# A change to a kernel

A Trainium2 kernel in raw Bass. Each change is traced through the code before it is run; then its result is given, and at the end why.

## The inputs

The reference program's inputs, by name, type and shape:

~~~text
L0_attn_hidden_states: float32 [32, 256, 128]
L0_attn_Wq: float32 [128, 128]
L0_attn_Wk: float32 [128, 128]
L0_attn_Wv: float32 [128, 128]
L0_attn_Wg: float32 [128, 128]
L0_attn_Wo: float32 [128, 128]
L0_attn_lepe_w: float32 [128, 1, 5]
L0_attn_lepe_b: float32 [128]
L0_ffn_W: float32 [128, 128]
L0_ffn_Wp: float32 [32, 128]
L0_ffn_bp: float32 [32]
L0_ffn_sim: float32 [32, 4]
L0_ffn_temp: float32 [1]
L0_ffn_Wd0: float32 [1, 128]
L0_ffn_Wu0: float32 [128, 1]
L0_ffn_Wd1: float32 [2, 128]
L0_ffn_Wu1: float32 [128, 2]
L0_ffn_Wd2: float32 [4, 128]
L0_ffn_Wu2: float32 [128, 4]
L0_ffn_Wd3: float32 [8, 128]
L0_ffn_Wu3: float32 [128, 8]
L1_attn_W: float32 [128, 384]
L1_attn_b: float32 [384]
L1_ffn_w_gate: float32 [16, 128]
L1_ffn_w1_e: float32 [16, 64, 128]
L1_ffn_w3_e: float32 [16, 64, 128]
L1_ffn_w2_e: float32 [16, 128, 64]
L1_ffn_w1_s: float32 [128, 128]
L1_ffn_w3_s: float32 [128, 128]
L1_ffn_w2_s: float32 [128, 128]
~~~

## The kernel

This version passes the check below. Parts that the changes do not touch are left out, as marked.

~~~python
from contextlib import ExitStack
import numpy as np
import concourse.bass as bass
from concourse import mybir
ALU = mybir.AluOpType
ACT = mybir.ActivationFunctionType
AX = mybir.AxisListType
F32 = mybir.dt.float32
F32R = mybir.dt.float32r
BF16 = mybir.dt.bfloat16
P = 128
SEQ = 256
TILES = 4
BLOCK = TILES * P
SEQS = BLOCK // SEQ
HEADS, HD = 8, 16
TAPS = 5
PROJ, RANKS = 32, (1, 2, 4, 8)
RANK_SUM, RANK_PAD = sum(RANKS), 16
SUB = 32
EXPERTS, GROUPS, EF = 16, 4, 64
CHUNKS = EXPERTS * EF // P
UNITS = P // EXPERTS
KV = P + HEADS
LOGITS = PROJ + len(RANKS)
ALLCH = CHUNKS + 1
EPS = 1e-5
CLAMP_MAX = float(np.log(1.0 / 0.01))
A_SCALE = HD ** -0.5
C_SCALE = P ** -0.5
MASKED = -9.0e15
WEIGHT_COLS = {}
CONST_COLS = {}
def _place(table, parts):
    at = 0
# ... lines 36 to 39 left out
N_WEIGHT = _place(WEIGHT_COLS, [("w1", ALLCH * P), ("w3", ALLCH * P), ("qk", 2 * P), ("g", P), ("v", P), ("base", P),
                                ("proj", PROJ), ("logit", len(RANKS)), ("down", RANK_PAD), ("cq", P), ("ck", P),
                                ("cv", P), ("gate", EXPERTS)])
W_LATE, W_SPLIT = WEIGHT_COLS["w3"][1], WEIGHT_COLS["v"][1]
W_SMALL = WEIGHT_COLS["down"][1] - WEIGHT_COLS["proj"][0]
N_CONST = _place(CONST_COLS, [("w2", ALLCH * P), ("sel_exp", CHUNKS * P), ("ident", P), ("wo", P), ("cos", BLOCK),
                              ("sin", BLOCK), ("hmask", P), ("hmask8", HEADS), ("taps", TAPS), ("tapb", 1),
                              ("bp", PROJ), ("bcq", 1), ("bck", 1), ("bcv", P), ("causal", P), ("order", len(RANKS)),
                              ("before", GROUPS * GROUPS), ("temp", 1), ("wp", P), ("sim", len(RANKS)),
                              ("bprep", P), ("ones", P), ("up", P), ("zero", TILES * EXPERTS),
# ... lines 50 to 55 stand in the diff
class Signal:
    def __init__(self, sem, per):
# ... lines 58 to 63 stand in the diff
    return not (isinstance(n, int) and n == 0)
def build(nc, x_dram, weight_dram, whole_dram, out_dram):
    blocks = x_dram.shape[0] // BLOCK
# ... lines 67 to 74 left out
    with ExitStack() as ctx:
        def sb(name, shape, dt=F32):
            return ctx.enter_context(nc.sbuf_tensor(name, shape, dt))
        def sig(name, per=1):
            return Signal(ctx.enter_context(nc.semaphore(name)), per)
        bank = [ctx.enter_context(nc.psum_tensor(f"bank{i}", [P, BLOCK], F32)) for i in range(8)]
        GB, UB, CB, YB = bank[0:4]
        A0, A1 = bank[4:6]
        B0, B1 = bank[6:8]
        w_raw = sb("w_raw", [P, N_WEIGHT])
        w_hi = sb("w_hi", [P, W_SPLIT], F32R)
        w_lo = sb("w_lo", [P, W_SPLIT], F32R)
        whole = sb("whole", [P, N_CONST])
        def hi(name, a=0, b=None):
            lo_, up_ = WEIGHT_COLS[name]
            return w_hi[:, lo_ + a:(up_ if b is None else lo_ + b)]
        def lo(name, a=0, b=None):
            lo_, up_ = WEIGHT_COLS[name]
            return w_lo[:, lo_ + a:(up_ if b is None else lo_ + b)]
        def by_unit(name):
            a, b = WEIGHT_COLS[name]
            return w_raw[:, a:a + CHUNKS * P].rearrange("p (e c r) -> p c e r", e=EXPERTS, r=UNITS)
        def routed(ap):
            return ap[:, 0:CHUNKS * P].rearrange("p (c e r) -> p c e r", e=EXPERTS, r=UNITS)
        def shared(name):
            a, b = WEIGHT_COLS[name]
            return w_raw[:, a + CHUNKS * P:b]
        def const(name, parts=P):
            a, b = CONST_COLS[name]
            return whole[0:parts, a:b]
        ident = const("ident")
        ident_b = sb("ident_b", [P, P], BF16)
        causal_b = sb("causal_b", [P, P], BF16)
        clamp_t = sb("clamp_t", [P, 1])
        escale = sb("escale", [P, 1])
        sim_sq = sb("sim_sq", [PROJ, 4])
        sim_n2 = sb("sim_n2", [PROJ, 4])
# ... lines 112 to 118 stand in the diff
        x0T_lo = sb("x0T_lo", [P, BLOCK], F32R)
        x3T_hi = [sb(f"x3T_hi{i}", [P, BLOCK], F32R) for i in range(2)]
        x3T_lo = [sb(f"x3T_lo{i}", [P, BLOCK], F32R) for i in range(2)]
# ... lines 122 to 125 left out
        v_one = sb("v_one", [P, TILES, KV])
# ... lines 127 to 132 left out
        vT = sb("vT", [P, SEQS, SEQ + 4])
        conv = sb("conv", [P, SEQS, SEQ])
# ... lines 135 to 146 left out
        proj_sq = sb("proj_sq", [P, TILES, PROJ])
# ... lines 148 to 154 stand in the diff
        lg_e = sb("lg_e", [P, TILES, 4])
        lg_sum = sb("lg_sum", [P, TILES])
        lw_max = sb("lw_max", [P, TILES])
        cand = sb("cand", [P, TILES, 4])
        cand_max = sb("cand_max", [P, TILES])
        first = sb("first", [P, TILES, 4])
# ... lines 161 to 171 stand in the diff
        row_sum = sb("row_sum", [P, TILES])
        row_inv = sb("row_inv", [P, TILES])
        probT = sb("probT", [P, SEQS, 3 * P])
# ... lines 175 to 200 left out
        comb = sb("comb", [P, TILES, P])
# ... lines 202 to 210 stand in the diff
        p_qk, p_v, p_g, p_kv = sig("p_qk", 2), sig("p_v"), sig("p_g"), sig("p_kv")
        p_qT, p_vT, p_num = sig("p_qT"), sig("p_vT"), sig("p_num", SEQS)
# ... lines 213 to 219 left out
        v_st = [sig(f"v_st{k}", TILES) for k in range(4)]
        g_ln = [sig(f"g_ln{k}", 10 if k == 0 else 11) for k in range(4)]
# ... lines 222 to 233 stand in the diff
        a_silu, v_gu, v_hid = sig("a_silu", ALLCH), sig("v_gu", ALLCH), sig("v_hid", CHUNKS)
        block = ctx.enter_context(nc.Block())
        @block.sync
        def _(sp):
            nc.sync.dma_start(whole[:, C_LATE:], whole_dram[:, C_LATE:]).then_inc(k_in.sem, 16)
# ... lines 239 to 244 stand in the diff
            for e in range(EXPERTS):
                rows, cols = e * EF % P, a + e * EF // P * P
# ... lines 247 to 266 left out
        def _(pe):
# ... lines 268 to 272 left out
            def tile(ap, t):
                return ap[:, t * P:(t + 1) * P]
            def transpose_tiles(out, src, eye, parts=P):
                for t in range(TILES):
                    last = nc.tensor.transpose(out[0:parts, t * P:(t + 1) * P], src(t), eye)
                return last
            def raw(name, a=0, b=None):
# ... lines 280 to 292 stand in the diff
                    pe.wait_ge(v_mix.sem, v_mix.at(n - 1))
# ... lines 294 to 299 stand in the diff
            def a_qk(n):
                for h, b in ((0, A0), (1, A1)):
# ... lines 302 to 310 left out
            def a_g_(n):
                pe.wait_ge(v_rope.sem, v_rope.at(n, 3))
                mm3(A0[:], hi("g"), lo("g"), x0T_hi[:], x0T_lo[:]).then_inc(p_g.sem, 1)
# ... lines 314 to 319 stand in the diff
                           start=i == 0, stop=i == 1)
                last.then_inc(p_kv.sem, 1)
# ... lines 322 to 338 left out
            def a_out(n):
                pe.wait_ge(g_oT.sem, g_oT.at(n))
                for t in range(TILES):
                    last = mm(tile(A1, t), tile(oT, t), const("wo"), start=True, stop=True)
                last.then_inc(p_y.sem, 1)
# ... lines 344 to 353 stand in the diff
                    last = mm(B0[:, t * w:(t + 1) * w], tile(xT[1], t), w_raw[:, a:b], start=True, stop=True)
# ... lines 355 to 395 stand in the diff
                    last.then_inc(p_pT.sem, 1)
            def c_av(n):
                pe.wait_ge(a_pT.sem, a_pT.at(n))
# ... lines 399 to 411 left out
            def d_cT(n):
# ... lines 413 to 415 left out
                transpose_tiles(CB, lambda t: comb[:, t], ident).then_inc(p_cT.sem, 1)
            def d_hidden(n, odd, c):
# ... lines 418 to 424 stand in the diff
                    pe.wait_ge(a_silu.sem, a_silu.at(n, c))
                w = c * P, (c + 1) * P
                mm3(GB[:], hi("w1", *w), lo("w1", *w), xh[:], xl[:]).then_inc(p_G.sem, 1)
# ... lines 428 to 430 left out
            def d_down(n, c):
# ... lines 432 to 435 left out
                if c == 0 and started(n):
# ... lines 437 to 447 stand in the diff
                if a: a_vT_(i)
                if d: d_hidden(i - 3, 1 - odd, 1)
                if c: c_pT(i - 2)
                if a: a_qk(i)
# ... lines 452 to 463 stand in the diff
                if a: a_num_(i)
# ... lines 465 to 471 left out
                if b: b_up(i - 1)
# ... lines 473 to 478 stand in the diff
                if b: c_xT(i - 1)
# ... lines 480 to 491 left out
        @block.scalar
# ... lines 493 to 514 stand in the diff
                    fn(x2[:, t, :], B1[:, t * P:(t + 1) * P], ACT.Identity, scale=rstd[1][:, t:t + 1],
                       bias=shift[1][:, t:t + 1]).then_inc(a_x2.sem, 1)
# ... lines 517 to 529 left out
            def a_vT_(n):
# ... lines 531 to 535 left out
                fn(neg_mean[:], v_sum[:], ACT.Copy, scale=-1.0 / SEQ).then_inc(a_mean.sem, 1)
                act.wait_ge(a_mean.sem, a_mean.at(n))
                for s in range(SEQS):
# ... lines 539 to 544 stand in the diff
                act.wait_ge(v_b.sem, v_b.at(n, B_LOGITS))
                fn(lg_e[:], lg_s[:], ACT.Exp).then_inc(a_b.sem, 1)
            def b_small(n):
                act.wait_ge(p_small.sem, p_small.at(n))
# ... lines 549 to 569 stand in the diff
                act.wait_ge(g_ln[2].sem, g_ln[2].at(n))
                for t in range(TILES):
                    fn(x3[odd][:, t, :], res[2][:, t, :], ACT.Identity, scale=rstd[2][:, t:t + 1],
                       bias=shift[2][:, t:t + 1]).then_inc(a_x3.sem, 1)
# ... lines 574 to 587 left out
            def d_silu(n, c):
# ... lines 589 to 591 left out
                fn(silu[:, c % 2], GB[:], ACT.Silu).then_inc(a_silu.sem, 1)
            def turn(i, odd):
# ... lines 594 to 599 stand in the diff
                if c: c_pT(i - 2)
                if d: d_silu(i - 3, 1)
                if b: copy_xT(i - 1, 1, B0)
                if b: b_small(i - 1)
# ... lines 604 to 612 stand in the diff
                if c: r_hi(i - 2, odd)
# ... lines 614 to 620 left out
# ... lines 621 to 626 stand in the diff
# ... lines 627 to 631 left out
        def _(dve):
            tt, ts, stt, red = (nc.vector.tensor_tensor, nc.vector.tensor_scalar, nc.vector.scalar_tensor_tensor,
# ... lines 634 to 668 stand in the diff
                return ap.rearrange("p (t d) -> p t d", t=TILES)
            def per_tile(ap, w=4):
                return ap.unsqueeze(2).broadcast_to([P, TILES, w])
            def all_tiles(ap, w=4):
                return ap.unsqueeze(1).broadcast_to([P, TILES, w])
# ... lines 674 to 712 left out
            def a_layer_norm(n):
                dve.wait_ge(g_ln[0].sem, g_ln[0].at(n))
                for t in range(TILES):
                    ts(x1[:, t, :], res[0][:, t, :], mean[0][:, t:t + 1], rstd[0][:, t:t + 1],
                       ALU.subtract, ALU.mult).then_inc(v_x1.sem, 1)
            def a_res(n, half):
# ... lines 719 to 761 stand in the diff
                       ret[:, :, e:e + 1].broadcast_to([P, TILES, k]), ALU.mult).then_inc(v_down.sem, 1)
                    at += k
                dve.wait_ge(v_down.sem, v_down.at(n, len(RANKS)))
# ... lines 765 to 806 left out
                    stt(groups(g_tie[:]), groups(g_diff[:]), 0.0, all_tiles(const("before"), GROUPS * GROUPS),
                        ALU.is_equal, ALU.mult).then_inc(v_r.sem, 1)
# ... lines 809 to 818 left out
            def b_res(n):
                dve.wait_ge(p_up.sem, p_up.at(n))
# ... lines 821 to 833 stand in the diff
                dve.wait_ge(v_rinv.sem, v_rinv.at(n))
                dve.wait_ge(p_av.sem, p_av.at(n))
# ... lines 836 to 887 left out
            def d_res(n, odd):
# ... lines 889 to 891 left out
                tt(res[3][:], x3[odd][:], tiles(YB[:]), ALU.add).then_inc(v_res[3].sem, 1)
# ... lines 893 to 898 stand in the diff
                if b: a_layer_norm(i - 1)
                if e: d_res(i - 4, odd)
# ... lines 901 to 914 stand in the diff
# ... lines 915 to 928 left out
# ... lines 929 to 934 stand in the diff
                if d: d_hid(i - 3, 7)
                if c: r_groups(i - 2, 4)
# ... lines 937 to 943 stand in the diff
# ... lines 944 to 947 left out
# ... lines 948 to 960 stand in the diff
                    tt(qk[:, 2 * h:2 * h + 2, :].rearrange("p t d -> p (t d)"), rope_c[:, h], rope_s[:, h],
                       ALU.add).then_inc(g_qk.sem, 1)
# ... lines 963 to 986 left out
            def b_norm(n):
                pool.wait_ge(v_b.sem, v_b.at(n, B_NORM2))
                tt(proj_rn[:], proj_n2c[:], const("neg_half"), ALU.pow).then_inc(g_b.sem, 1)
# ... lines 990 to 993 left out
            def x3_lo(n, odd):
                pool.wait_ge(a_xT[3].sem, a_xT[3].at(n))
                pool.wait_ge(a_x3h.sem, a_x3h.at(n))
                tt(x3T_lo[odd][:], xT[3][:], x3T_hi[odd][:].bitcast(F32), ALU.subtract).then_inc(g_x3l.sem, 1)
# ... lines 998 to 1003 stand in the diff
# ... lines 1004 to 1029 left out
    c["order"] = np.tile(np.arange(4, 0, -1), (P, 1))
    g = np.arange(GROUPS)
    c["before"] = np.tile((g[None, :] < g[:, None]).reshape(1, -1), (P, 1))
# ... lines 1033 to 1038 left out
        lo, up = CONST_COLS[name]
# ... lines 1040 to 1044 left out
        lo, up = table[name]
# ... lines 1046 to 1055 left out
    down = np.concatenate([moe("w2_e").transpose(0, 2, 1).reshape(EXPERTS * EF, P), moe("w2_s").T], axis=0)
    rows = lambda a: np.repeat(a.reshape(1, -1), P, axis=0)
    up = np.zeros((3, SUB, P), np.float32)
    up[:, 0:RANK_SUM] = np.concatenate([ffn(f"Wu{i}").T for i in range(4)], axis=0)
    up = up.reshape(3 * SUB, P)
# ... lines 1061 to 1066 left out
    whole = _constants()
# ... lines 1068 to 1086 left out
~~~

## The check

Each version is built for the chip and then run in the instruction-level simulator with its race detector on. The run must end, and the outputs must be finite and agree with the reference within bounds. A version can fail by a data race, a semaphore race, a deadlock, NaN or inf, wrong values, a read of memory that it has not written, or a refusal by the build. The simulator fills memory that was never written with NaN and refuses most reads of bytes that still belong to an earlier tile.

## Change 1, to the kernel above

~~~diff
--- before.py
+++ after.py
@@ -50,6 +50,10 @@
                               ("carry", TILES * EXPERTS), ("half", TILES), ("neg_half", TILES), ("quarter", TILES),
                               ("inv_p", TILES), ("eps", TILES)])
 C_LATE = CONST_COLS["sel_exp"][1]
+W_FFN = WEIGHT_COLS["base"][0], WEIGHT_COLS["down"][1]
+W_ATT = WEIGHT_COLS["cq"][0], WEIGHT_COLS["cv"][1]
+THIRD = 16
+HALF = 4 * THIRD
 LATE_LOADS = 2 + EXPERTS
 def n_is(n, least):
     return not isinstance(n, int) or n >= least
@@ -58,6 +62,8 @@
         self.sem, self.per = sem, per
     def at(self, n, k=None):
         return n * self.per + (self.per if k is None else k)
+def opening(i):
+    return isinstance(i, int) and i == 0
 def second(i):
     return isinstance(i, int) and i == 1
 def started(n):
@@ -112,7 +118,6 @@
         sim_rn = sb("sim_rn", [PROJ, 4])
         sim_s = sb("sim_s", [PROJ, 4])
         b_logit = sb("b_logit", [P, LOGITS])
-        bcq_s = sb("bcq_s", [P, 1])
         x_in = sb("x_in", [P, 2, TILES, P])
         xT = [sb(f"x{k}T", [P, BLOCK]) for k in range(4)]
         x0T_hi = sb("x0T_hi", [P, BLOCK], F32R)
@@ -148,7 +153,6 @@
         proj_n2 = sb("proj_n2", [P, TILES])
         proj_n2c = sb("proj_n2c", [P, TILES])
         proj_rn = sb("proj_rn", [P, TILES])
-        proj_b = sb("proj_b", [P, TILES, LOGITS])
         lg = sb("lg", [P, TILES, 4])
         lg_max = sb("lg_max", [P, TILES])
         lg_s = sb("lg_s", [P, TILES, 4])
@@ -161,11 +165,15 @@
         ret = sb("ret", [P, TILES, 4])
         small = sb("small", [P, TILES, W_SMALL])
         down_m = sb("down_m", [P, TILES, RANK_SUM])
-        down_x = sb("down_x", [P, TILES, 3, SUB])
-        downT = sb("downT", [3 * SUB, BLOCK], F32R)
-        up_x = sb("up_x", [3 * SUB, P], F32R)
+        down_x = sb("down_x", [P, TILES, 4, THIRD])
+        downT = sb("downT", [P, BLOCK // 2], F32R)
+        up_raw = sb("up_raw", [P, P])
+        up_h = sb("up_h", [P, P], F32R)
+        up_d = sb("up_d", [P, P])
+        up_part = sb("up_part", [P, 2, P])
+        up_x = sb("up_x", [P, 2, P], F32R)
+        up_m = sb("up_m", [P, 3, 2])
         cqT = sb("cqT", [P, BLOCK])
-        ckT = sb("ckT", [P, BLOCK])
         cv = sb("cv", [P, TILES, P])
         neg_max = sb("neg_max", [P, TILES])
         prob = sb("prob", [P, SEQS, 3 * P])
@@ -202,9 +210,17 @@
         silu = sb("silu", [P, 2, BLOCK])
         gu = sb("gu", [P, 2, BLOCK])
         hid = sb("hid", [P, 2, BLOCK])
+        centre = prob[:].rearrange("p s c -> p (s c)")[:, 0:3 * P]
+        pair_T = probT[:].rearrange("p s c -> p (s c)")[:, 0:2 * P]
         w_in, k_in, late_in, x_st = sig("w_in"), sig("k_in"), sig("late_in"), sig("x_st", 16)
         x_ld = [sig(f"x_ld{i}", 16) for i in range(2)]
-        setup_v, setup_a, setup_p, setup_g = sig("setup_v"), sig("setup_a"), sig("setup_p"), sig("setup_g")
+        up_in = sig("up_in", 6 * 16)
+        s_zero, s_small, s_norm, s_n2, s_pow = sig("s_zero", 4), sig("s_small", 5), sig("s_norm"), sig("s_n2"), sig("s_pow")
+        s_scale, s_sim, s_psim, s_logit = sig("s_scale"), sig("s_sim"), sig("s_psim"), sig("s_logit", 3)
+        s_high, s_low, s_late_h, s_late_l = sig("s_high"), sig("s_low"), sig("s_late_h", 4), sig("s_late_l", 4)
+        s_sum, s_ffn, s_bias, s_psum, s_att = sig("s_sum"), sig("s_ffn", 3), sig("s_bias", 3), sig("s_psum"), sig("s_att")
+        s_tr, s_wT, s_pair, s_pair_a = sig("s_tr"), sig("s_wT"), sig("s_pair"), sig("s_pair_a")
+        s_uph, s_up = sig("s_uph"), sig("s_up", 8)
         p_xT = [sig(f"p_x{k}T") for k in range(4)]
         a_xT = [sig(f"a_x{k}T") for k in range(4)]
         a_x0h, g_x0l, a_x3h, g_x3l = sig("a_x0h"), sig("g_x0l"), sig("a_x3h"), sig("g_x3l")
@@ -222,12 +238,12 @@
         v_x1, a_x2, a_x3 = sig("v_x1", TILES), sig("a_x2", TILES), sig("a_x3", TILES)
         a_x4 = sig("a_x4", TILES)
         p_small, p_dnT, p_up = sig("p_small"), sig("p_dnT"), sig("p_up")
-        B_NORM2, B_LOGITS = 4, 7
-        v_b, g_b, a_b, v_down, a_dnT = sig("v_b", 13), sig("g_b"), sig("a_b"), sig("v_down", len(RANKS) + 2), sig("a_dnT")
+        B_NORM2, B_LOGITS = 3, 6
+        v_b, g_b, a_b, v_down, a_dnT = sig("v_b", 12), sig("g_b"), sig("a_b"), sig("v_down", len(RANKS) + 2), sig("a_dnT")
         a_small = sig("a_small")
-        p_cq, p_ck, p_cv, p_s, p_pT, p_av = sig("p_cq"), sig("p_ck"), sig("p_cv"), sig("p_s", 2), sig("p_pT", 2), sig("p_av")
-        a_cq, a_ck, v_cv, v_max, a_exp, a_pT, v_rinv = (sig("a_cq"), sig("a_ck"), sig("v_cv"), sig("v_max", 4),
-                                                        sig("a_exp", 4), sig("a_pT", 2), sig("v_rinv"))
+        p_cq, p_cv, p_s, p_pT, p_av = sig("p_cq"), sig("p_cv"), sig("p_s", 2), sig("p_pT", 2), sig("p_av")
+        a_cq, a_cv, v_max, a_exp, a_pT, v_rinv = (sig("a_cq"), sig("a_cv"), sig("v_max", 4), sig("a_exp", 4),
+                                                  sig("a_pT", 2), sig("v_rinv"))
         R_MASKED, R_TOP = 13, 17
         p_gate, a_ez, v_r, p_cT = sig("p_gate"), sig("a_ez"), sig("v_r", 29), sig("p_cT")
         p_G, p_U, p_w2 = sig("p_G", ALLCH), sig("p_U", ALLCH), sig("p_w2", ALLCH)
@@ -239,6 +255,12 @@
             nc.sync.dma_start(x_in[:, 0], x_view[0]).then_inc(x_ld[0].sem, 16)
             nc.sync.dma_start(w_raw[:, W_LATE:], weight_dram[:, W_LATE:]).then_inc(w_in.sem, 16)
             nc.sync.dma_start(x_in[:, 1], x_view[1]).then_inc(x_ld[1].sem, 16)
+            a, b = CONST_COLS["up"]
+            sp.wait_ge(s_zero.sem, s_zero.at(0))
+            for u in range(2):
+                for part in range(3):
+                    at = u * HALF + part * THIRD
+                    nc.sync.dma_start(up_raw[at:at + THIRD], whole_dram[part * SUB:part * SUB + THIRD, a:b]).then_inc(up_in.sem, 16)
             nc.sync.dma_start(w_raw[:, 0:W_LATE], weight_dram[:, 0:W_LATE]).then_inc(late_in.sem, 16)
             a, b = CONST_COLS["w2"]
             nc.sync.dma_start(whole[:, a + CHUNKS * P:b], whole_dram[:, a + CHUNKS * P:b]).then_inc(late_in.sem, 16)
@@ -280,13 +302,26 @@
                 first, end = WEIGHT_COLS[name]
                 return w_raw[:, first + a:(end if b is None else first + b)]
             pe.wait_ge(k_in.sem, 16)
-            pe.wait_ge(setup_v.sem, 1)
-            mm(A0[0:PROJ, 0:4], const("ones", PROJ)[:, 0:PROJ], sim_sq[:], start=True, stop=True).then_inc(setup_p.sem, 1)
-            pe.wait_ge(setup_v.sem, 7)
-            mm(A1[:, 0:4], const("wp", PROJ), sim_s[:], start=True, stop=True)
-            mm(B0[:, 0:4], const("bprep", PROJ), sim_s[:], start=True, stop=True).then_inc(setup_p.sem, 1)
-            pe.wait_ge(setup_v.sem, 13)
-            pe.wait_ge(setup_a.sem, 4)
+            def s_norm_():
+                pe.wait_ge(s_small.sem, s_small.at(0))
+                mm(YB[0:PROJ, 0:4], const("ones", PROJ)[:, 0:PROJ], sim_sq[:], start=True, stop=True).then_inc(s_norm.sem, 1)
+            def s_logit_():
+                pe.wait_ge(s_sim.sem, s_sim.at(0))
+                mm(UB[:, 0:4], const("wp", PROJ), sim_s[:], start=True, stop=True)
+                mm(UB[:, 4:8], const("bprep", PROJ), sim_s[:], start=True, stop=True).then_inc(s_psim.sem, 1)
+            def s_ffn_():
+                pe.wait_ge(s_logit.sem, s_logit.at(0))
+                mm(GB[:, 0:W_FFN[1] - W_FFN[0]], const("ones"), w_raw[:, slice(*W_FFN)], start=True, stop=True).then_inc(s_sum.sem, 1)
+            def s_att_():
+                pe.wait_ge(s_bias.sem, s_bias.at(0))
+                mm(CB[:, 0:3 * P], const("ones"), centre, start=True, stop=True).then_inc(s_psum.sem, 1)
+            def s_turn():
+                pe.wait_ge(s_att.sem, s_att.at(0))
+                nc.tensor.transpose(YB[:, 0:P], raw("cq"), ident)
+                nc.tensor.transpose(YB[:, P:2 * P], raw("ck"), ident).then_inc(s_tr.sem, 1)
+            def s_pair_():
+                pe.wait_ge(s_wT.sem, s_wT.at(0))
+                mm(CB[:, 0:P], pair_T[:, 0:P], pair_T[:, P:2 * P], start=True, stop=True).then_inc(s_pair.sem, 1)
             def a_xT_(n, half, load):
                 pe.wait_ge(x_ld[half].sem, x_ld[half].at(load))
                 if started(n):
@@ -294,6 +329,8 @@
                 transpose_tiles(A0, lambda t: x_in[:, half, t], ident).then_inc(p_xT[0].sem, 1)
             def a_vT_(n):
                 pe.wait_ge(g_x0l.sem, g_x0l.at(n))
+                if not started(n):
+                    pe.wait_ge(s_low.sem, s_low.at(0))
                 if started(n):
                     pe.wait_ge(v_res[0].sem, v_res[0].at(n - 1))
                 mm3(A1[:], hi("v"), lo("v"), x0T_hi[:], x0T_lo[:]).then_inc(p_vT.sem, 1)
@@ -314,6 +351,8 @@
             def a_kv(n):
                 pe.wait_ge(g_qk.sem, g_qk.at(n))
                 pe.wait_ge(a_v.sem, a_v.at(n))
+                if not started(n):
+                    pe.wait_ge(s_zero.sem, s_zero.at(0, 2))
                 for s in range(SEQS):
                     for i in range(2):
                         last = mm(A1[:, s * SEQ:s * SEQ + KV], qk[:, 2 * s + i, P:2 * P], v_one[:, 2 * s + i, :],
@@ -344,10 +383,12 @@
             def b_xT(n):
                 pe.wait_ge(v_x1.sem, v_x1.at(n))
                 if started(n):
-                    pe.wait_ge(a_pT.sem, a_pT.at(n - 1, 1))
+                    pe.wait_ge(a_pT.sem, a_pT.at(n - 1))
                 transpose_tiles(B0, lambda t: x1[:, t], ident).then_inc(p_xT[1].sem, 1)
             def b_small(n):
                 pe.wait_ge(a_xT[1].sem, a_xT[1].at(n))
+                if not started(n):
+                    pe.wait_ge(s_ffn.sem, s_ffn.at(0))
                 a, b = WEIGHT_COLS["proj"][0], WEIGHT_COLS["down"][1]
                 w = b - a
                 for t in range(TILES):
@@ -355,41 +396,47 @@
                 last.then_inc(p_small.sem, 1)
             def b_dnT(n):
                 pe.wait_ge(v_down.sem, v_down.at(n))
-                transpose_tiles(B0, lambda t: down_x[:, t].rearrange("p a r -> p (a r)"), ident, parts=3 * SUB).then_inc(p_dnT.sem, 1)
+                for i in range(2):
+                    last = nc.tensor.transpose(tile(B0, i), down_x[:, 2 * i:2 * i + 2].rearrange("p t a r -> p (t a r)"), ident)
+                last.then_inc(p_dnT.sem, 1)
             def b_up(n):
                 pe.wait_ge(a_dnT.sem, a_dnT.at(n))
                 if started(n):
                     pe.wait_ge(a_ez.sem, a_ez.at(n - 1))
+                else:
+                    pe.wait_ge(s_up.sem, s_up.at(0))
                 for t in range(TILES):
                     mm(tile(B1, t), tile(xT[1], t), raw("base"), start=True, stop=False)
-                    last = mm(tile(B1, t), tile(downT, t), up_x[:], start=False, stop=True)
+                    last = mm(tile(B1, t), tile(downT, t // 2), up_x[:, t % 2], start=False, stop=True)
                 last.then_inc(p_up.sem, 1)
             def c_xT(n):
                 pe.wait_ge(a_x2.sem, a_x2.at(n))
                 transpose_tiles(B0, lambda t: x2[:, t], ident).then_inc(p_xT[2].sem, 1)
             def c_project(n):
                 pe.wait_ge(a_xT[2].sem, a_xT[2].at(n))
+                if not started(n):
+                    pe.wait_ge(s_pair_a.sem, s_pair_a.at(0))
                 mm(B1[:], raw("cq"), xT[2][:], start=True, stop=True).then_inc(p_cq.sem, 1)
-                mm(B0[:], raw("ck"), xT[2][:], start=True, stop=True).then_inc(p_ck.sem, 1)
             def c_value(n):
-                pe.wait_ge(a_cq.sem, a_cq.at(n))
-                for t in range(TILES):
-                    last = mm(tile(B1, t), tile(xT[2], t), raw("cv"), start=True, stop=True)
+                for t in range(TILES):
+                    last = mm(tile(B0, t), tile(xT[2], t), raw("cv"), start=True, stop=True)
                 last.then_inc(p_cv.sem, 1)
             def c_scores(n):
-                pe.wait_ge(a_ck.sem, a_ck.at(n))
-                for s, b in ((0, B0), (1, B1)):
+                if not started(n):
+                    pe.wait_ge(s_small.sem, s_small.at(0))
+                pe.wait_ge(a_cq.sem, a_cq.at(n))
+                for s, b in ((0, B1), (1, B0)):
                     if s == 1:
-                        pe.wait_ge(v_cv.sem, v_cv.at(n))
+                        pe.wait_ge(a_cv.sem, a_cv.at(n))
                     q0, q1 = tile(cqT, 2 * s), tile(cqT, 2 * s + 1)
-                    k0, k1 = tile(ckT, 2 * s), tile(ckT, 2 * s + 1)
-                    mm(b[:, 0:P], ident_b[:], causal_b[:], start=True, stop=False)
-                    mm(b[:, 0:P], q0, k0, start=False, stop=True)
-                    mm(b[:, P:2 * P], q1, k0, start=True, stop=True)
-                    mm(b[:, 2 * P:3 * P], ident_b[:], causal_b[:], start=True, stop=False)
+                    k0, k1 = tile(xT[2], 2 * s), tile(xT[2], 2 * s + 1)
+                    diagonal = b[:].rearrange("p (i w) -> p i w", w=2 * P)[:, :, 0:P]
+                    mm(diagonal, ident_b[:], causal_b[:].unsqueeze(1).broadcast_to([P, 2, P]), start=True, stop=False)
+                    mm(b[:, 0:P], q0, k0, start=False, stop=False)
+                    mm(b[:, P:2 * P], q1, k0, start=False, stop=False)
                     mm(b[:, 2 * P:3 * P], q1, k1, start=False, stop=True).then_inc(p_s.sem, 1)
             def c_pT(n):
-                for s, b in ((0, B0), (1, B1)):
+                for s, b in ((0, B1), (1, B0)):
                     pe.wait_ge(a_exp.sem, a_exp.at(n, 2 * s + 2))
                     for i in range(3):
                         last = nc.tensor.transpose(b[:, i * P:(i + 1) * P], prob[:, s, i * P:(i + 1) * P], ident)
@@ -418,7 +465,7 @@
                 xh, xl = x3T_hi[odd], x3T_lo[odd]
                 if c == 0 and not started(n):
                     pe.wait_ge(late_in.sem, LATE_LOADS * 16)
-                    pe.wait_ge(setup_v.sem, 13 + 4)
+                    pe.wait_ge(s_late_l.sem, s_late_l.at(0))
                 if c == 0:
                     pe.wait_ge(g_x3l.sem, g_x3l.at(n))
                 if c > 0 or started(n):
@@ -437,11 +484,14 @@
                     pe.wait_ge(v_res[3].sem, v_res[3].at(n - 1))
                 a = CONST_COLS["w2"][0] + c * P
                 for t in range(TILES):
-                    last = mm(tile(YB, t), tile(hid[:, c % 2], t), whole[:, a:a + P], start=c == 0 and t == 0, stop=c == CHUNKS and t == TILES - 1)
+                    last = mm(tile(YB, t), tile(hid[:, c % 2], t), whole[:, a:a + P],
+                              start=c == 0 and t == 0, stop=c == CHUNKS and t == TILES - 1)
                 last.then_inc(p_w2.sem, 1)
             def turn(i, odd, load=None):
                 a, b, c, d, e = live(i), live(i - 1), live(i - 2), live(i - 3), live(i - 4)
                 if a: a_xT_(i, odd, load)
+                if opening(i): s_norm_()
+                if opening(i): s_logit_()
                 if d: d_hidden(i - 3, 1 - odd, 0)
                 if d: d_cT(i - 3)
                 if c: c_scores(i - 2)
@@ -452,12 +502,15 @@
                 if c: c_av(i - 2)
                 if b: b_xT(i - 1)
                 if a: a_g_(i)
+                if opening(i): s_ffn_()
+                if opening(i): s_att_()
                 if d: d_down(i - 3, 0)
                 if b: b_small(i - 1)
                 if a: a_v_(i)
                 if d: d_hidden(i - 3, 1 - odd, 2)
                 if a: a_kv(i)
                 if a: a_qT_(i)
+                if opening(i): s_turn()
                 if d: d_hidden(i - 3, 1 - odd, 3)
                 if d: d_down(i - 3, 1)
                 if d: d_hidden(i - 3, 1 - odd, 4)
@@ -473,6 +526,7 @@
                 if d: d_hidden(i - 3, 1 - odd, 6)
                 if d: d_down(i - 3, 5)
                 if a: a_aT(i)
+                if opening(i): s_pair_()
                 if d: d_hidden(i - 3, 1 - odd, 7)
                 if d: d_down(i - 3, 6)
                 if d: d_hidden(i - 3, 1 - odd, 8)
@@ -493,22 +547,30 @@
         def _(act):
             fn = nc.scalar.activation
             act.wait_ge(k_in.sem, 16)
-            act.wait_ge(setup_v.sem, 2)
-            fn(escale[:], clamp_t[:], ACT.Exp).then_inc(setup_a.sem, 1)
-            fn(bcq_s[:], const("bcq"), ACT.Copy, scale=C_SCALE).then_inc(setup_a.sem, 1)
-            fn(up_x[:], const("up", 3 * SUB), ACT.Copy).then_inc(setup_a.sem, 1)
-            act.wait_ge(w_in.sem, 16)
-            fn(w_hi[:, W_LATE:], w_raw[:, W_LATE:W_SPLIT], ACT.Copy).then_inc(setup_a.sem, 1)
-            act.wait_ge(setup_a.sem, 4)
-            act.wait_ge(setup_v.sem, 13)
+            act.wait_ge(s_small.sem, s_small.at(0, 2))
+            fn(escale[:], clamp_t[:], ACT.Exp).then_inc(s_scale.sem, 1)
+            def split():
+                act.wait_ge(w_in.sem, 16)
+                fn(w_hi[:, W_LATE:], w_raw[:, W_LATE:W_SPLIT], ACT.Copy).then_inc(s_high.sem, 1)
+            def s_up_():
+                act.wait_ge(up_in.sem, up_in.at(0))
+                act.wait_ge(s_zero.sem, s_zero.at(0))
+                fn(up_h[:], up_raw[:], ACT.Copy).then_inc(s_uph.sem, 1)
+            def s_turn():
+                act.wait_ge(s_tr.sem, s_tr.at(0))
+                fn(pair_T, YB[:, 0:2 * P], ACT.Copy).then_inc(s_wT.sem, 1)
+            def s_pair_():
+                act.wait_ge(s_pair.sem, s_pair.at(0))
+                a, b = WEIGHT_COLS["cq"]
+                fn(w_raw[:, a:b], CB[:, 0:P], ACT.Copy, scale=C_SCALE).then_inc(s_pair_a.sem, 1)
             def split_late():
                 act.wait_ge(late_in.sem, LATE_LOADS * 16)
                 for name in ("w1", "w3"):
-                    fn(routed(hi(name)), by_unit(name), ACT.Copy).then_inc(setup_a.sem, 1)
-                    fn(hi(name, CHUNKS * P), shared(name), ACT.Copy).then_inc(setup_a.sem, 1)
+                    fn(routed(hi(name)), by_unit(name), ACT.Copy).then_inc(s_late_h.sem, 1)
+                    fn(hi(name, CHUNKS * P), shared(name), ACT.Copy).then_inc(s_late_h.sem, 1)
             def copy_xT(n, k, b):
                 act.wait_ge(p_xT[k].sem, p_xT[k].at(n))
-                fn(xT[k][:], b[:], ACT.Copy).then_inc(a_xT[k].sem, 1)
+                fn(xT[k][:], b[:], ACT.Identity, bias=const("ones")[:, 0:1]).then_inc(a_xT[k].sem, 1)
             def b_layer_norm(n):
                 act.wait_ge(g_ln[1].sem, g_ln[1].at(n))
                 for t in range(TILES):
@@ -539,6 +601,8 @@
                     fn(v_cent[:, s * SEQ:(s + 1) * SEQ], vT[:, s, 2:2 + SEQ], ACT.Identity,
                        bias=neg_mean[:, s:s + 1]).then_inc(a_cent.sem, 1)
             def a_tap0(n):
+                if not started(n):
+                    act.wait_ge(s_zero.sem, s_zero.at(0))
                 fn(conv[:], vT[:, :, 0:SEQ], ACT.Identity, scale=const("taps")[:, 0:1],
                    bias=const("tapb")).then_inc(a_tap.sem, 1)
             def b_exp(n):
@@ -549,21 +613,22 @@
                 fn(small[:].rearrange("p t c -> p (t c)"), B0[:, 0:TILES * W_SMALL], ACT.Copy).then_inc(a_small.sem, 1)
             def b_dnT(n):
                 act.wait_ge(p_dnT.sem, p_dnT.at(n))
-                fn(downT[:], B0[0:3 * SUB, :], ACT.Copy).then_inc(a_dnT.sem, 1)
+                fn(downT[:], B0[:, 0:2 * P], ACT.Copy).then_inc(a_dnT.sem, 1)
             def c_qkv(n):
                 act.wait_ge(p_cq.sem, p_cq.at(n))
-                fn(cqT[:], B1[:], ACT.Identity, scale=C_SCALE, bias=bcq_s[:]).then_inc(a_cq.sem, 1)
-                act.wait_ge(p_ck.sem, p_ck.at(n))
-                fn(ckT[:], B0[:], ACT.Identity, bias=const("bck")).then_inc(a_ck.sem, 1)
+                fn(cqT[:], B1[:], ACT.Copy).then_inc(a_cq.sem, 1)
+            def c_value(n):
+                act.wait_ge(p_cv.sem, p_cv.at(n))
+                fn(cv[:].rearrange("p t d -> p (t d)"), B0[:], ACT.Copy).then_inc(a_cv.sem, 1)
             def c_exp(n):
-                for s, b in ((0, B0), (1, B1)):
+                for s, b in ((0, B1), (1, B0)):
                     act.wait_ge(v_max.sem, v_max.at(n, 2 * s + 2))
                     for i, (a, w) in enumerate(((0, P), (P, 2 * P))):
                         t = 2 * s + i
                         fn(prob[:, s, a:a + w], b[:, a:a + w], ACT.Exp, bias=neg_max[:, t:t + 1],
                            accum_out=row_sum[:, t:t + 1]).then_inc(a_exp.sem, 1)
             def c_pT(n):
-                for s, b in ((0, B0), (1, B1)):
+                for s, b in ((0, B1), (1, B0)):
                     act.wait_ge(p_pT.sem, p_pT.at(n, s + 1))
                     fn(probT[:, s, :], b[:, 0:3 * P], ACT.Copy).then_inc(a_pT.sem, 1)
             def c_norm(n, odd):
@@ -594,6 +659,7 @@
                 a, b, c, d, e = live(i), live(i - 1), live(i - 2), live(i - 3), live(i - 4)
                 if d: d_silu(i - 3, 0)
                 if a: x0_hi(i)
+                if opening(i): split()
                 if second(i): split_late()
                 if c: c_exp(i - 2)
                 if a: a_vT_(i)
@@ -604,9 +670,12 @@
                 if a: a_g_(i)
                 if a: a_v_(i)
                 if a: a_tap0(i)
+                if opening(i): s_turn()
+                if opening(i): s_up_()
                 if d: d_silu(i - 3, 2)
                 if a: a_qT_(i)
                 if d: d_silu(i - 3, 3)
+                if opening(i): s_pair_()
                 if b: b_exp(i - 1)
                 if c: c_norm(i - 2, odd)
                 if d: d_silu(i - 3, 4)
@@ -621,6 +690,7 @@
                 if d: d_silu(i - 3, 8)
                 if b: copy_xT(i - 1, 2, B0)
                 if b: c_qkv(i - 1)
+                if b: c_value(i - 1)
             for i in range(LEAD):
                 turn(i, i % 2)
             with act.Fori(0, loops) as k:
@@ -634,35 +704,70 @@
                                 nc.vector.tensor_reduce)
             dve.wait_ge(k_in.sem, 16)
             sim = const("sim", PROJ)
-            tt(sim_sq[:], sim, sim, ALU.mult).then_inc(setup_v.sem, 1)
-            ts(clamp_t[:], const("temp"), CLAMP_MAX, None, ALU.min).then_inc(setup_v.sem, 1)
-            nc.vector.tensor_copy(ident_b[:], ident).then_inc(setup_v.sem, 1)
-            nc.vector.tensor_copy(causal_b[:], const("causal")).then_inc(setup_v.sem, 1)
-            dve.wait_ge(setup_p.sem, 1)
-            ts(sim_n2[:], A0[0:PROJ, 0:4], 1e-24, None, ALU.max).then_inc(setup_v.sem, 1)
-            nc.vector.memset(down_x[:], 0.0).then_inc(setup_v.sem, 1)
-            dve.wait_ge(setup_g.sem, 2)
-            dve.wait_ge(setup_a.sem, 1)
-            stt(sim_s[:], sim, escale[0:PROJ, 0:1], sim_rn[:], ALU.mult, ALU.mult).then_inc(setup_v.sem, 1)
-            dve.wait_ge(w_in.sem, 16)
-            dve.wait_ge(setup_a.sem, 4)
-            tt(w_lo[:, W_LATE:], w_raw[:, W_LATE:W_SPLIT], w_hi[:, W_LATE:].bitcast(F32), ALU.subtract).then_inc(setup_v.sem, 1)
-            dve.wait_ge(setup_p.sem, 2)
-            a, b = WEIGHT_COLS["logit"]
-            nc.vector.tensor_copy(w_raw[:, a:b], A1[:, 0:4]).then_inc(setup_v.sem, 1)
-            nc.vector.tensor_copy(b_logit[:, PROJ:LOGITS], B0[:, 0:4]).then_inc(setup_v.sem, 1)
-            nc.vector.tensor_copy(b_logit[:, 0:PROJ], const("bp")).then_inc(setup_v.sem, 1)
-            tt(up_x[SUB:2 * SUB], const("up")[SUB:2 * SUB], up_x[SUB:2 * SUB].bitcast(F32), ALU.subtract).then_inc(setup_v.sem, 1)
-            a, b = WEIGHT_COLS["base"]
-            tt(w_raw[:, a:b], w_raw[:, a:b], ident, ALU.add).then_inc(setup_v.sem, 1)
-            dve.wait_ge(setup_g.sem, 2 + 3)
-            dve.wait_ge(setup_v.sem, 13)
+            tt(sim_sq[:], sim, sim, ALU.mult).then_inc(s_small.sem, 1)
+            ts(clamp_t[:], const("temp"), CLAMP_MAX, None, ALU.min).then_inc(s_small.sem, 1)
+            nc.vector.tensor_copy(ident_b[:], ident).then_inc(s_small.sem, 1)
+            nc.vector.tensor_copy(causal_b[:], const("causal")).then_inc(s_small.sem, 1)
+            nc.vector.memset(down_x[:], 0.0).then_inc(s_small.sem, 1)
+            def w_cols(a, b):
+                return w_raw[:, a:b]
+            def split():
+                dve.wait_ge(w_in.sem, 16)
+                dve.wait_ge(s_high.sem, s_high.at(0))
+                tt(w_lo[:, W_LATE:], w_raw[:, W_LATE:W_SPLIT], w_hi[:, W_LATE:].bitcast(F32), ALU.subtract).then_inc(s_low.sem, 1)
+            def s_norm_():
+                dve.wait_ge(s_norm.sem, s_norm.at(0))
+                ts(sim_n2[:], YB[0:PROJ, 0:4], 1e-24, None, ALU.max).then_inc(s_n2.sem, 1)
+            def s_sim_():
+                dve.wait_ge(s_pow.sem, s_pow.at(0))
+                dve.wait_ge(s_scale.sem, s_scale.at(0))
+                stt(sim_s[:], sim, escale[0:PROJ, 0:1], sim_rn[:], ALU.mult, ALU.mult).then_inc(s_sim.sem, 1)
+            def s_logit_():
+                dve.wait_ge(s_psim.sem, s_psim.at(0))
+                dve.wait_ge(w_in.sem, 16)
+                nc.vector.tensor_copy(w_cols(*WEIGHT_COLS["logit"]), UB[:, 0:4]).then_inc(s_logit.sem, 1)
+                nc.vector.tensor_copy(b_logit[:, PROJ:LOGITS], UB[:, 4:8]).then_inc(s_logit.sem, 1)
+                nc.vector.tensor_copy(b_logit[:, 0:PROJ], const("bp")).then_inc(s_logit.sem, 1)
+            def s_ffn_():
+                dve.wait_ge(s_sum.sem, s_sum.at(0))
+                dve.wait_ge(s_logit.sem, s_logit.at(0))
+                w = w_cols(*W_FFN)
+                stt(w, GB[:, 0:W_FFN[1] - W_FFN[0]], -1.0 / P, w, ALU.mult, ALU.add).then_inc(s_ffn.sem, 1)
+                dve.wait_ge(s_ffn.sem, s_ffn.at(0, 1))
+                w = w_cols(WEIGHT_COLS["proj"][0], WEIGHT_COLS["logit"][1])
+                stt(w, b_logit[:], 1.0 / P, w, ALU.mult, ALU.add).then_inc(s_ffn.sem, 1)
+                w = w_cols(*WEIGHT_COLS["base"])
+                tt(w, w, ident, ALU.add).then_inc(s_ffn.sem, 1)
+            def s_bias_():
+                dve.wait_ge(w_in.sem, 16)
+                for i, (name, bias) in enumerate((("cq", "bcq"), ("ck", "bck"))):
+                    stt(centre[:, i * P:(i + 1) * P], ident, const(bias), w_cols(*WEIGHT_COLS[name]), ALU.mult, ALU.subtract).then_inc(s_bias.sem, 1)
+                stt(centre[:, 2 * P:3 * P], const("bcv"), 1.0 / P, w_cols(*WEIGHT_COLS["cv"]), ALU.mult, ALU.subtract).then_inc(s_bias.sem, 1)
+            def s_att_():
+                dve.wait_ge(s_psum.sem, s_psum.at(0))
+                w = w_cols(*W_ATT)
+                stt(w, CB[:, 0:3 * P], 1.0 / P, w, ALU.mult, ALU.add).then_inc(s_att.sem, 1)
+            def s_up_():
+                up = lambda k: dve.wait_ge(s_up.sem, s_up.at(0, k))
+                part = lambda k: const("hmask8").rearrange("p (u k) -> p u k", k=4)[:, :, k]
+                tt(up_m[:, 0], part(0), part(2), ALU.add).then_inc(s_up.sem, 1)
+                ts(up_m[:, 2], part(1), 1.0 / A_SCALE, None, ALU.mult).then_inc(s_up.sem, 1)
+                up(1)
+                ts(up_m[:, 1], up_m[:, 0], 1.0 / A_SCALE, None, ALU.mult).then_inc(s_up.sem, 1)
+                dve.wait_ge(s_uph.sem, s_uph.at(0))
+                tt(up_d[:], up_raw[:], up_h[:].bitcast(F32), ALU.subtract).then_inc(s_up.sem, 1)
+                up(4)
+                for u in range(2):
+                    ts(up_part[:, u], up_d[:], up_m[:, 2, u:u + 1], None, ALU.mult).then_inc(s_up.sem, 1)
+                up(6)
+                for u in range(2):
+                    stt(up_x[:, u], up_h[:].bitcast(F32), up_m[:, 1, u:u + 1], up_part[:, u], ALU.mult, ALU.add).then_inc(s_up.sem, 1)
             def split_late():
                 dve.wait_ge(late_in.sem, LATE_LOADS * 16)
-                dve.wait_ge(setup_a.sem, 4 + 4)
+                dve.wait_ge(s_late_h.sem, s_late_h.at(0))
                 for name in ("w1", "w3"):
-                    tt(routed(lo(name)), by_unit(name), routed(hi(name).bitcast(F32)), ALU.subtract).then_inc(setup_v.sem, 1)
-                    tt(lo(name, CHUNKS * P), shared(name), hi(name, CHUNKS * P).bitcast(F32), ALU.subtract).then_inc(setup_v.sem, 1)
+                    tt(routed(lo(name)), by_unit(name), routed(hi(name).bitcast(F32)), ALU.subtract).then_inc(s_late_l.sem, 1)
+                    tt(lo(name, CHUNKS * P), shared(name), hi(name, CHUNKS * P).bitcast(F32), ALU.subtract).then_inc(s_late_l.sem, 1)
             def heads(ap):
                 return ap.rearrange("p (h d) -> p h d", d=HD)
             def tiles(ap):
@@ -719,43 +824,41 @@
                 dve.wait_ge(p_y.sem, p_y.at(n))
                 tt(res[0][:], x_in[:, half], tiles(A1[:]), ALU.add).then_inc(v_res[0].sem, 1)
                 norm_stats(0, n)
-            def b_norm(n, part):
+            def b_norm(n):
                 bb = lambda k: dve.wait_ge(v_b.sem, v_b.at(n, k))
-                if part == 0:
-                    dve.wait_ge(a_small.sem, a_small.at(n))
-                    tt(proj_b[:], small[:, :, 0:LOGITS], all_tiles(b_logit[:], LOGITS), ALU.add).then_inc(v_b.sem, 1)
-                if part == 1:
-                    bb(1)
-                    tt(proj_sq[:], proj_b[:, :, 0:PROJ], proj_b[:, :, 0:PROJ], ALU.mult).then_inc(v_b.sem, 1)
-                    bb(2)
-                    red(proj_n2[:], proj_sq[:], AX.X, ALU.add).then_inc(v_b.sem, 1)
-                    bb(3)
-                    ts(proj_n2c[:], proj_n2[:], 1e-24, None, ALU.max).then_inc(v_b.sem, 1)
+                dve.wait_ge(a_small.sem, a_small.at(n))
+                tt(proj_sq[:], small[:, :, 0:PROJ], small[:, :, 0:PROJ], ALU.mult).then_inc(v_b.sem, 1)
+                bb(1)
+                red(proj_n2[:], proj_sq[:], AX.X, ALU.add).then_inc(v_b.sem, 1)
+                bb(2)
+                ts(proj_n2c[:], proj_n2[:], 1e-24, None, ALU.max).then_inc(v_b.sem, 1)
             def b_logits(n):
                 bb = lambda k: dve.wait_ge(v_b.sem, v_b.at(n, k))
                 dve.wait_ge(g_b.sem, g_b.at(n))
-                tt(lg[:], proj_b[:, :, PROJ:LOGITS], per_tile(proj_rn[:]), ALU.mult).then_inc(v_b.sem, 1)
+                tt(lg[:], small[:, :, PROJ:LOGITS], per_tile(proj_rn[:]), ALU.mult).then_inc(v_b.sem, 1)
+                bb(4)
+                red(lg_max[:], lg[:], AX.X, ALU.max).then_inc(v_b.sem, 1)
                 bb(5)
-                red(lg_max[:], lg[:], AX.X, ALU.max).then_inc(v_b.sem, 1)
-                bb(6)
                 tt(lg_s[:], lg[:], per_tile(lg_max[:]), ALU.subtract).then_inc(v_b.sem, 1)
             def b_first(n):
                 bb = lambda k: dve.wait_ge(v_b.sem, v_b.at(n, k))
+                bb(6)
+                stt(cand[:], lg_s[:], 0.0, all_tiles(const("order")), ALU.is_equal, ALU.mult).then_inc(v_b.sem, 1)
                 bb(7)
-                stt(cand[:], lg_s[:], 0.0, all_tiles(const("order")), ALU.is_equal, ALU.mult).then_inc(v_b.sem, 1)
+                red(cand_max[:], cand[:], AX.X, ALU.max).then_inc(v_b.sem, 1)
                 bb(8)
-                red(cand_max[:], cand[:], AX.X, ALU.max).then_inc(v_b.sem, 1)
-                bb(9)
                 tt(first[:], cand[:], per_tile(cand_max[:]), ALU.is_equal).then_inc(v_b.sem, 1)
             def b_weigh(n):
                 bb = lambda k: dve.wait_ge(v_b.sem, v_b.at(n, k))
+                if not started(n):
+                    dve.wait_ge(s_small.sem, s_small.at(0))
                 dve.wait_ge(a_b.sem, a_b.at(n))
                 red(lg_sum[:], lg_e[:], AX.X, ALU.add).then_inc(v_b.sem, 1)
+                bb(10)
+                nc.vector.reciprocal(lw_max[:], lg_sum[:]).then_inc(v_b.sem, 1)
                 bb(11)
-                nc.vector.reciprocal(lw_max[:], lg_sum[:]).then_inc(v_b.sem, 1)
+                tt(ret[:], first[:], per_tile(lw_max[:]), ALU.mult).then_inc(v_b.sem, 1)
                 bb(12)
-                tt(ret[:], first[:], per_tile(lw_max[:]), ALU.mult).then_inc(v_b.sem, 1)
-                bb(13)
                 at = 0
                 for e, k in enumerate(RANKS):
                     tt(down_m[:, :, at:at + k], small[:, :, PROJ + 4 + at:PROJ + 4 + at + k],
@@ -821,13 +924,10 @@
                 for t in range(TILES):
                     nc.vector.bn_stats(stats[1][:, t, :], B1[:, t * P:(t + 1) * P]).then_inc(v_st[1].sem, 1)
             def c_max(n):
-                for s, b in ((0, B0), (1, B1)):
+                for s, b in ((0, B1), (1, B0)):
                     dve.wait_ge(p_s.sem, p_s.at(n, s + 1))
                     for i, (a, w) in enumerate(((0, P), (P, 2 * P))):
                         red(neg_max[:, 2 * s + i:2 * s + i + 1], b[:, a:a + w], AX.X, ALU.max, negate=True).then_inc(v_max.sem, 1)
-            def c_value(n):
-                dve.wait_ge(p_cv.sem, p_cv.at(n))
-                tt(cv[:], tiles(B1[:]), const("bcv").unsqueeze(1).broadcast_to([P, TILES, P]), ALU.add).then_inc(v_cv.sem, 1)
             def c_res(n):
                 dve.wait_ge(a_exp.sem, a_exp.at(n))
                 nc.vector.reciprocal(row_inv[:], row_sum[:]).then_inc(v_rinv.sem, 1)
@@ -893,6 +993,11 @@
                 norm_stats(3, n)
             def turn(i, odd):
                 a, b, c, d, e = live(i), live(i - 1), live(i - 2), live(i - 3), live(i - 4)
+                if opening(i): s_norm_()
+                if opening(i): s_sim_()
+                if opening(i): split()
+                if opening(i): s_logit_()
+                if opening(i): s_bias_()
                 if d: d_gu(i - 3, 0)
                 if c: c_max(i - 2)
                 if d: d_hid(i - 3, 0)
@@ -901,14 +1006,15 @@
                 if a: a_rope(i)
                 if c: c_res(i - 2)
                 if d: d_gu(i - 3, 1)
-                if b: b_norm(i - 1, 0)
                 if d: d_hid(i - 3, 1)
                 if d: d_gu(i - 3, 2)
-                if b: b_norm(i - 1, 1)
+                if b: b_norm(i - 1)
                 if d: d_hid(i - 3, 2)
                 if d: d_gu(i - 3, 3)
                 if b: b_logits(i - 1)
+                if opening(i): s_att_()
                 if a: a_kv(i)
+                if opening(i): s_ffn_()
                 if d: d_hid(i - 3, 3)
                 if b: b_first(i - 1)
                 if b: b_weigh(i - 1)
@@ -929,6 +1035,7 @@
                 if c: r_groups(i - 2, 2)
                 if d: d_hid(i - 3, 6)
                 if a: a_mix(i)
+                if opening(i): s_up_()
                 if second(i): split_late()
                 if c: r_groups(i - 2, 3)
                 if d: d_gu(i - 3, 7)
@@ -937,7 +1044,6 @@
                 if d: d_gu(i - 3, 8)
                 if a: a_res(i, odd)
                 if c: r_combine(i - 2)
-                if b: c_value(i - 1)
             for i in range(LEAD):
                 turn(i, i % 2)
             with dve.Fori(0, loops) as k:
@@ -948,13 +1054,14 @@
         @block.gpsimd
         def _(pool):
             tt = nc.gpsimd.tensor_tensor
+            nc.gpsimd.memset(up_raw[:], 0.0).then_inc(s_zero.sem, 1)
+            nc.gpsimd.memset(v_one[:, :, P:KV], 1.0).then_inc(s_zero.sem, 1)
+            nc.gpsimd.memset(vT[:, :, 0:2], 0.0).then_inc(s_zero.sem, 1)
+            nc.gpsimd.memset(vT[:, :, SEQ + 2:SEQ + 4], 0.0).then_inc(s_zero.sem, 1)
             pool.wait_ge(k_in.sem, 16)
-            nc.gpsimd.memset(v_one[:, :, P:KV], 1.0).then_inc(setup_g.sem, 1)
-            pool.wait_ge(setup_v.sem, 5)
-            tt(sim_rn[:], sim_n2[:], const("neg_half", PROJ), ALU.pow).then_inc(setup_g.sem, 1)
-            nc.gpsimd.memset(vT[:, :, 0:2], 0.0).then_inc(setup_g.sem, 1)
-            nc.gpsimd.memset(vT[:, :, SEQ + 2:SEQ + 4], 0.0).then_inc(setup_g.sem, 1)
-            nc.gpsimd.memset(conv[:], 0.0).then_inc(setup_g.sem, 1)
+            def s_pow_():
+                pool.wait_ge(s_n2.sem, s_n2.at(0))
+                tt(sim_rn[:], sim_n2[:], const("neg_half", PROJ), ALU.pow).then_inc(s_pow.sem, 1)
             def a_rope(n):
                 for h in range(2):
                     pool.wait_ge(v_rope.sem, v_rope.at(n, 3 * h + 3))
@@ -998,6 +1105,7 @@
             def turn(i, odd):
                 a, b, c, d, e = live(i), live(i - 1), live(i - 2), live(i - 3), live(i - 4)
                 if a: x0_lo(i)
+                if opening(i): s_pow_()
                 if a: a_rope(i)
                 if c: ln_of(2, i - 2)
                 if b: b_norm(i - 1)
~~~

### Trace

1. Hunks in order.
- Constants W_FFN, W_ATT, THIRD=16, HALF=64; helper `opening`.
- Buffers: bcq_s, ckT and proj_b go; down_x becomes [P,4,4,16], downT [P,256], up_x [P,2,P]; up_raw, up_h, up_d, up_part, up_m are new. `centre` aliases prob, `pair_T` aliases probT.
- Semaphores: setup_* become about twenty s_* signals plus up_in; p_ck, a_ck and v_cv go, a_cv arrives; v_b falls from 13 to 12.
- Sync: six 16-row loads into up_raw.
- PE: setup moves into turn 0 on YB, UB, GB, CB; dnT, up, project, value and scores change, with B0 and B1 swapped for attention.
- ACT: split, s_up_, s_turn, s_pair_; `copy_xT` adds one; c_value is new there.
- DVE: setup functions; b_norm loses the bias add; c_value goes.
- Pool: four memsets first, the conv memset goes, s_pow_ moves.

2. Resources. SBUF bytes per partition: removed 4+2048+576, down_x 1536 to 1024, downT 2048 to 1024; the up buffers go from 512 to 512·3+1024·2+24 = 3608. The net is negative. About 19 semaphores are added, against the 256 on the core that the Trainium skill's overview gives, of which some are reserved; the full list is not printed, but its visible part is below that.

3. Does adding one in `copy_xT` preserve the FFN? `stt(w, GB..., -1.0 / P, w, ...)` subtracts column means from base, proj, logit and down (128+32+4+16 = 180 columns, within one bank). x1 is `(res - mean) * rstd`, so its features sum to zero, and (x+1)·Wc = x·W. Adding `b_logit/P` to proj and logit makes the ones row contribute exactly b_logit, which replaces proj_b. Base then gains ident, so B1 holds the old value plus one in every feature. The bn_stats of B1 and the normalisation of x2 from B1 cancel that constant. The algebra holds for xT[1].

4. Attention. centre is ident·bias − W for cq and ck, and bcv/P − W for cv. The ones matmul gives bias − column sum, and `1.0 / P` adds it back: centred weights plus bias/P. x2 is normalised, so (x+1)·W' = xW + bias. Next, Wq' and Wk' are transposed into YB, copied to pair_T, and `mm(CB[:, 0:P], pair_T[:, 0:P], pair_T[:, P:2 * P])` gives lhsT.T@rhs = Wq'Wk'ᵀ = G, scaled by C_SCALE into cq. `mm(B1[:], raw("cq"), xT[2][:])` is Gᵀxᵀ, and q·x equals the old score, with bias and scale.

5. Are xT[0] and xT[3] also shifted? The printed calls are `copy_xT(i - 1, 1, B0)` and `copy_xT(i - 1, 2, B0)`. The bodies of x0_hi and r_hi are left out, so whether they call copy_xT is not visible. A call there would shift operands of uncompensated weights (qk, g, v, w1, w3, gate). This stays an open risk.

6. Scores. `diagonal` is columns 0:128 and 256:384. Its matmul with start=True clears the bank's bits and sets only those columns. q0·k0 accumulates onto 0:128. q1·k0 on 128:256 finds clear bits and overwrites, as the skill's PSUM page states for a matmul without first_mm. q1·k1 accumulates and signals p_s. The values agree, and the broadcast operand is a read.

7. B0/B1 hand-offs. c_project writes B1 after c_xT waited a_x2, whose ACT instructions read B1. c_value writes B0 after c_project waited `a_xT[2]`, the reader of B0. Scores s=0 on B1 wait a_cq, and s=1 on B0 wait a_cv. c_pT waits a_exp. b_xT now needs s=1's probT copy done, and `a_pT.at(n - 1)` is the full count of 2. xT[2] read as keys in turn i is rewritten only after p_xT[2], which comes later on the in-order PE. cv is rewritten after p_cv, which follows the preceding c_av on PE; its next reader follows the a_cv wait.

8. Up path. down_x pairs transpose to partitions (t, a, r) = 2·4·16 = 128. For u=0 the loads go to partitions 0, 16, 32; for u=1 to 64, 80, 96; the rest stays zero from the memset, and sp waits s_zero 4. With hmask8 selecting 16-partition heads at value A_SCALE, up_m row 1 selects parts 0 and 2 and row 2 selects part 1, each as 1 after ×4. up_x is then high, low, high and zero outside its half, matching `up_x[:, t % 2]` and `tile(downT, t // 2)`. hmask8's fill is not printed, nor are the down_x writes; indices 0..2 with 15 ranks still fit. s_up counts: 1, 2, 3, up_d 4, parts 6, end 8; waits 1, 4, 6 and 8 fit.

9. Turn 0 for a cycle.
- PE: a_xT_, then s_norm_ waits s_small 5, DVE's first work.
- Pool: x0_lo then s_pow_, which needs s_n2 from DVE. DVE's s_sim_ follows, with s_scale from ACT's first instruction. PE's s_logit_ then runs.
- DVE split waits s_high; ACT issues that after x0_hi, which needs only p_xT[0].
- a_vT_ waits s_low. s_ffn_ on PE waits s_logit 3, s_att_ waits s_bias 3; DVE emits both before a_rope.
- PE s_turn follows a_qT_ and waits s_att. ACT s_turn precedes ACT's a_qT_ but needs only PE's a_qT_ issue, whose waits are left out.
- ACT s_pair_ waits for PE after a_aT. The printed ACT work of stage a before it ends with a_qT_, so nothing printed closes a loop. ACT lines 614 to 620 are not shown.

10. Setup banks. YB: DVE's read is behind s_n2, s_pow and s_sim before s_turn writes. CB: s_att is waited before s_pair_. GB and UB: s_ffn and s_logit are waited before turn 3. pair_T and centre precede prob's use in turn 2, ordered by s_tr and s_pair. cq's rewrite is closed for c_project by s_pair_a.

11. b_norm counts: 3, then 6, 9, 12; waits 1, 2, 4, 5, 6, 7, 8, 10, 11, 12 match. B_NORM2 = 3 and B_LOGITS = 6 fit pool and ACT. `small` is overwritten by ACT after p_small, and PE has by then waited the previous v_down.

12. Removed memset and waits. conv is fully written by a_tap0, which waits s_zero 4 for vT's edges. v_one is covered by `s_zero.at(0, 2)`. ident_b and causal_b are covered by s_small in c_scores, down_x by b_weigh, and late weights by s_late_l. No read of unwritten bytes appears.

13. Weighing: no printed line yields a fault. The riskiest new access is the B0/B1 swap, closed by `pe.wait_ge(a_pT.sem, a_pT.at(n - 1))` and the a_cv wait. The main remaining doubt is wrong values through an unseen copy_xT caller, then a hang through unseen turn-0 waits. The forecast is that the version passes.

Verdict before the run: it passes the check (chance of passing: 69 in 100).

### Result

The version passed the check.

## Why change 1 passed

A near version failed with a data race:

~~~text
PsumBankConflict: PSUM bank conflict (core 0): PE WRITE(bank7) and the earlier PE WRITE(bank7) both use PSUM bank 7, partitions 0-31, and nothing orders them: the earlier instruction is PE instruction #104 and engine PE is only synchronized with PE instructions through #102. PSUM collision: two Tensor Engine matmuls from different row tiles (stationary operands at SBUF partitions 0 and 64, tiling mode 64x128) write the same PSUM bank quadrant (partitions 0-127 and 0-127) without ordering. The PE array runs different row tiles of one tiling mode concurrently; on trn2 this is NRT error 1004 (PSUM_COLLISION) at 4 or more fp32 columns per matmul and silently wrong sums at 1-2 columns.
[cut]
~~~

From that version to this one (the hunks that bear on the fault; one other is left out):

~~~diff
--- before.py
+++ after.py
@@ -171,6 +171,7 @@
         up_h = sb("up_h", [P, P], F32R)
         up_d = sb("up_d", [P, P])
-        up_x = sb("up_x", [P, P], F32R)
-        up_m = sb("up_m", [P, 3])
+        up_part = sb("up_part", [P, 2, P])
+        up_x = sb("up_x", [P, 2, P], F32R)
+        up_m = sb("up_m", [P, 3, 2])
         cqT = sb("cqT", [P, BLOCK])
         cv = sb("cv", [P, TILES, P])
@@ -406,7 +407,6 @@
                     pe.wait_ge(s_up.sem, s_up.at(0))
                 for t in range(TILES):
-                    rows = slice(t % 2 * HALF, t % 2 * HALF + 3 * THIRD)
                     mm(tile(B1, t), tile(xT[1], t), raw("base"), start=True, stop=False)
-                    last = mm(tile(B1, t), tile(downT[rows], t // 2), up_x[rows], start=False, stop=True)
+                    last = mm(tile(B1, t), tile(downT, t // 2), up_x[:, t % 2], start=False, stop=True)
                 last.then_inc(p_up.sem, 1)
             def c_xT(n):
@@ -750,16 +750,17 @@
             def s_up_():
                 up = lambda k: dve.wait_ge(s_up.sem, s_up.at(0, k))
-                m8 = const("hmask8")
-                tt(up_m[:, 0:1], m8[:, 1:2], m8[:, 5:6], ALU.add).then_inc(s_up.sem, 1)
+                part = lambda k: const("hmask8").rearrange("p (u k) -> p u k", k=4)[:, :, k]
+                tt(up_m[:, 0], part(0), part(2), ALU.add).then_inc(s_up.sem, 1)
+                ts(up_m[:, 2], part(1), 1.0 / A_SCALE, None, ALU.mult).then_inc(s_up.sem, 1)
                 up(1)
-                ts(up_m[:, 1:2], up_m[:, 0:1], 1.0 / A_SCALE, None, ALU.mult).then_inc(s_up.sem, 1)
-                up(2)
-                ts(up_m[:, 2:3], up_m[:, 1:2], -1.0, 1.0, ALU.mult, ALU.add).then_inc(s_up.sem, 1)
+                ts(up_m[:, 1], up_m[:, 0], 1.0 / A_SCALE, None, ALU.mult).then_inc(s_up.sem, 1)
                 dve.wait_ge(s_uph.sem, s_uph.at(0))
                 tt(up_d[:], up_raw[:], up_h[:].bitcast(F32), ALU.subtract).then_inc(s_up.sem, 1)
                 up(4)
-                ts(up_d[:], up_d[:], up_m[:, 1:2], None, ALU.mult).then_inc(s_up.sem, 1)
-                up(5)
-                stt(up_x[:], up_h[:].bitcast(F32), up_m[:, 2:3], up_d[:], ALU.mult, ALU.add).then_inc(s_up.sem, 1)
+                for u in range(2):
+                    ts(up_part[:, u], up_d[:], up_m[:, 2, u:u + 1], None, ALU.mult).then_inc(s_up.sem, 1)
+                up(6)
+                for u in range(2):
+                    stt(up_x[:, u], up_h[:].bitcast(F32), up_m[:, 1, u:u + 1], up_part[:, u], ALU.mult, ALU.add).then_inc(s_up.sem, 1)
             def split_late():
                 dve.wait_ge(late_in.sem, LATE_LOADS * 16)
~~~

The place where this change could most easily have broken is `b_up`. Two tiles share each transposed block of `downT`, tile t's rows lying in one 64-partition half. The passing line multiplies the whole block: `mm(tile(B1, t), tile(downT, t // 2), up_x[:, t % 2], ...)`. Its operands span all 128 partitions, so every matmul of `b_up` uses all 128 rows of the array. The other tile's rows are cancelled by zeros: `s_up_` builds `up_x[:, u]` from the masks `up_m[:, 1, u:u + 1]` and `up_m[:, 2, u:u + 1]`.

The near version instead sliced `rows = slice(t % 2 * HALF, t % 2 * HALF + 3 * THIRD)`, so stationary operands started at partition 0 for even t and 64 for odd t. The message reports exactly those starts, "tiling mode 64x128", writing bank7, which is `B1` (`B0, B1 = bank[6:8]`). The likely pair is an even and an odd tile's `downT` matmul; the message numbers only the earlier one, #104.

The deciding rule is in the message and the PSUM page: different row tiles of one tiling mode may not write one bank quadrant at the same time, and software must order them. TensorE queue order does not.

The trace in hindsight. The forecast was right, but no step decided this point. Step 8 checked the `up_x` layout for values only, "matching `up_x[:, t % 2]` and `tile(downT, t // 2)`", and step 13 named the B0/B1 swap as riskiest; neither asked which row tiles write B1.

Step 8's masks agree with the printed lines, given its assumption on `hmask8`'s fill: `up_m[:, 2]` comes from part(1) by `1.0 / A_SCALE`, which is 4, and `up_m[:, 1]` from parts 0 and 2 by the same factor. Its `s_up` counts are right too.

Steps 5, 8 and 9 left doubts on unprinted lines: `copy_xT` callers, `hmask8`'s fill and turn-0 waits. The pass settles these for the simulated run; the chip was not run.

To carry over. When small-K matmuls are packed by slicing operands at different start partitions, check whether two of them write the same PSUM bank and quadrants without ordering; a full-128-partition operand with zeroed rows avoids the row tiles.
